# A change to a kernel

A Trainium2 kernel in raw Bass. Each change is traced through the code before it is run; then its result is given, and at the end why.

## The inputs

From the reference program:

~~~python
kernel_name = 'mk_vit_tower_d1_tok_img512_r4_b901d8'
~~~

The reference program's inputs, by name, type and shape:

~~~text
x: float32 [4, 3, 224, 224]
L0_tok_W: float32 [128, 48]
L0_tok_b: float32 [128]
L0_tok_cls: float32 [1, 1, 128]
L0_attn_Wq: float32 [128, 128]
L0_attn_bq: float32 [128]
L0_attn_Wk: float32 [128, 128]
L0_attn_bk: float32 [128]
L0_attn_Wv: float32 [128, 128]
L0_attn_bv: float32 [128]
L0_attn_Wa: float32 [1, 128]
L0_attn_ba: float32 [1]
L0_attn_Wb: float32 [1, 128]
L0_attn_bb: float32 [1]
L0_attn_cwq: float32 [128, 1, 4]
L0_attn_cbq: float32 [128]
L0_attn_cwk: float32 [128, 1, 4]
L0_attn_cbk: float32 [128]
L0_attn_cwv: float32 [128, 1, 4]
L0_attn_cbv: float32 [128]
L0_attn_norm_w: float32 [128]
L0_attn_Wg: float32 [128, 128]
L0_attn_bg: float32 [128]
L0_attn_Wo: float32 [128, 128]
L0_attn_bo: float32 [128]
L0_ffn_gfc1_w: float32 [128, 128]
L0_ffn_gfc1_b: float32 [128]
L0_ffn_gfc2_w: float32 [8, 128]
L0_ffn_gfc2_b: float32 [8]
L0_ffn_W1: float32 [512, 128]
L0_ffn_b1: float32 [512]
L0_ffn_W2: float32 [128, 512]
L0_ffn_b2: float32 [128]
L0_ffn_ln_g: float32 [128]
L0_ffn_ln_b: float32 [128]
L0_ffn_tv_W1: float32 [8, 512, 128]
L0_ffn_tv_b1: float32 [8, 512]
L0_ffn_tv_W2: float32 [8, 128, 512]
L0_ffn_tv_b2: float32 [8, 128]
L0_ffn_tv_ln_g: float32 [8, 128]
L0_ffn_tv_ln_b: float32 [8, 128]
~~~

## The kernel

This version passes the check below. Parts that the changes do not touch are left out, as marked.

~~~python
import concourse.bass as bass
from concourse import mybir
from contextlib import ExitStack
F32 = mybir.dt.float32
ALU = mybir.AluOpType
ACT = mybir.ActivationFunctionType
AX = mybir.AxisListType
NB = 4
IMG, PATCH = 224, 4
GRID = IMG // PATCH
TOK = GRID * GRID + 1
D = 128
C = 128
STEPS = -(-TOK // C)
LAST = TOK - C * (STEPS - 1)
PIX = 3 * PATCH * PATCH
KX = PIX + 3
TAPS = 4
HIST = TAPS - 1
MASKED = (1, 2, 3, 4)
SUB = 32
# ... lines 22 to 31 left out
def need(engine, semaphore, value):
    if not isinstance(value, int) or value > 0:
        engine.wait_ge(semaphore, value)
def apart(engine):
    engine.nop(nofuse=True)
def vit_tower(nc, x, tok_WT, tok_b, tok_cls, projections, biases, taps_kvq, norm_w, WoT, bo, gfc1_wT, gfc1_b, gfc2_wT, gfc2_b, W1, b1, W2, b2, ln_g, ln_b,
              tv_W1, tv_b1, tv_W2, tv_b2, tv_ln_g, tv_ln_b, out):
    ctx = ExitStack()
    with ctx:
        def sb(name, shape, dt=F32):
            return ctx.enter_context(nc.sbuf_tensor(name, shape, dt))
        def sem(name):
            return ctx.enter_context(nc.semaphore(name))
        ident = sb("ident", [D, D])
# ... lines 46 to 50 left out
        ones = sb("ones", [D, D])
        half_neg = sb("half_neg", [D, 4])
        half_pos = sb("half_pos", [D, 4])
        euler = sb("euler", [D, 8])
# ... lines 55 to 57 left out
        Wo_T = sb("Wo_T", [D, D])
        gfc1_T = sb("gfc1_T", [D, D])
        gfc1_bc = sb("gfc1_bc", [D, 1])
        bo_rows = sb("bo_rows", [D, D])
# ... lines 62 to 68 stand in the diff
            offset[0] += n
            t = work[:, at:at + n]
            if len(shape) == 2:
                return t.rearrange("p (a c) -> p a c", a=shape[0])
            if len(shape) == 3:
                return t.rearrange("p (a b c) -> p a b c", a=shape[0], b=shape[1])
            return t
        xt = [tile(NB * C, NB, C) for _ in range(2)]
# ... lines 77 to 88 stand in the diff
        kd = [tile(NB * D, NB, D) for _ in range(2)]
        vt = [tile(NB * D, NB, D) for _ in range(2)]
        prologue_end = offset[0]
        newblk = {k: tile(NB * SUB, NB, SUB) for k in range(1, 5)}
        N5 = tile(NB * 32, NB, 32)
        N6 = tile(NB * 64, NB, 64)
        pairs = tile(NB * SUB // 2, NB, SUB // 2)
        Xd = [tile(NB * SUB, NB, SUB) for _ in range(2)]
        Yd = [tile(NB * SUB, NB, SUB) for _ in range(2)]
        X = [tile(NB * C, NB, C) for _ in range(2)]
        Y = tile(NB * 64, NB, 64)
        state = tile(NB * D, NB, D)
# ... lines 101 to 107 left out
        og = tile(NB * D, NB, D)
        ogT = tile(NB * D, NB, D)
        hn = tile(NB * D, NB, D)
        hnT = tile(NB * D, NB, D)
        relu_h = tile(NB * D, NB, D)
        attention_end = offset[0]
        stats1 = sb("stats1", [D, NB, 6])
        mv1 = sb("mv1", [D, NB, 2])
        var1e = sb("var1e", [D, NB])
        rstd1 = sb("rstd1", [D, NB])
        logit = sb("logit", [D, 8])
        expo = sb("expo", [D, 8])
# ... lines 120 to 125 left out
        rk2 = sb("rk2", [D, NB])
        cneg = sb("cneg", [D, NB])
        knorm = sb("knorm", [D, NB])
# ... lines 129 to 136 stand in the diff
        stats2 = sb("stats2", [D, NB, 6])
        mv2 = sb("mv2", [D, NB, 2])
        var2e = sb("var2e", [D, NB])
# ... lines 140 to 146 stand in the diff
            return t[:, 0:NB * 32].rearrange("p (b c) -> p b c", b=NB)
        def by64(t):
            return t[:, 0:NB * 64].rearrange("p (b c) -> p b c", b=NB)
        PRO = 7000
        pro = work[:, prologue_start:prologue_start + PRO]
# ... lines 152 to 171 left out
        xt_in = [sem("xt_in0"), sem("xt_in1")]
# ... lines 173 to 182 left out
        h0_ps = sem("h0_ps")
        h0_kept = sem("h0_kept")
        stats1_done = sem("stats1_done")
# ... lines 186 to 193 stand in the diff
        kvg_ps = sem("kvg_ps")
        kvg_ready = sem("kvg_ready")
        logit_ready = sem("logit_ready")
        expo_ready = sem("expo_ready")
        expo1_ready = sem("expo1_ready")
        ab_ready = sem("ab_ready")
        ab0_ready = sem("ab0_ready")
        q_ps = sem("q_ps")
# ... lines 202 to 206 left out
        glast_ready = sem("glast_ready")
# ... lines 208 to 211 left out
        knorm_ready = sem("knorm_ready")
        vsum_ready = sem("vsum_ready")
        vmean_ready = sem("vmean_ready")
        vt_ready = sem("vt_ready")
        cdecay_ready = sem("cdecay_ready")
        kd_ready = sem("kd_ready")
        kk_ps = sem("kk_ps")
        kq_ps = sem("kq_ps")
        B_ready = sem("B_ready")
        P_ready = sem("P_ready")
# ... lines 222 to 230 stand in the diff
        Y5ps_done = sem("Y5ps_done")
        pairs_ready = sem("pairs_ready")
        X_ready = sem("X_ready")
        Y_ready = sem("Y_ready")
        Y5_ready = sem("Y5_ready")
        X5_ready = sem("X5_ready")
# ... lines 237 to 239 left out
        Rn_ready = sem("Rn_ready")
# ... lines 241 to 245 left out
        o_ready = sem("o_ready")
        dm_ps = sem("dm_ps")
        state_ready = sem("state_ready")
# ... lines 249 to 253 left out
        ogT_ready = sem("ogT_ready")
        wo_ps = sem("wo_ps")
# ... lines 256 to 262 left out
        hnT_ready = sem("hnT_ready")
        gf_ps = sem("gf_ps")
        relu_ready = sem("relu_ready")
        hn_out = sem("hn_out")
        hnT_out = sem("hnT_out")
        def sub(r):
            return slice(SUB * r, SUB * (r + 1))
        def on(j, lag):
            return not isinstance(j, int) or 0 <= j + lag < STEPS
        first, last = -2, STEPS + 1
# ... lines 273 to 276 left out
        LE, LF, LI, LC, LH = 2, 1, 0, -1, -2
# ... lines 278 to 293 left out
        ffn = make_ffn(nc, ctx, sb, sem, work, locals())
        @block.sync
        def _(sp):
            sp.wait_ge(We_zero, 1)
            for dst, src in embedding:
                sp.dma_start(dst, src).then_inc(we_in, 16)
            for dst, src in weights_early[0::2]:
                sp.dma_start(dst, src).then_inc(w_in, 16)
            ffn["load"](sp)
            def body(j, par):
                s = j + LE + 1
                if 2 <= s < STEPS:
                    sp.wait_ge(xs_ready, s - 1)
                    sp.dma_start(xt[s % 2][0:KX], x[:, :, s * C:(s + 1) * C]).then_inc(xt_in[s % 2], 16)
                if 0 <= j - TV_FROM < NE:
                    ffn["load_tv"](sp, j - TV_FROM)
                if on(j, LH):
# ... lines 311 to 318 stand in the diff
        def _(act):
            for s in (0, 1):
                act.dma_start(xt[s][0:KX], x[:, :, s * C:(s + 1) * C]).then_inc(xt_in[s], 16)
            for dst, src in weights_early[1::2]:
                act.dma_start(dst, src).then_inc(w_in, 16)
            def body(j, par):
                p = 1 - par
                def kvg_out(b):
                    if on(j, LF):
# ... lines 328 to 335 left out
                        if b == NB - 1:
                            ins.then_inc(logit_ready, 1)
                        nc.scalar.activation(kvg[s % 3][:, b, :], bank[4 - b % 2][:, 0:384], ACT.Silu).then_inc(kvg_ready, 1)
                kvg_out(0)
                kvg_out(1)
                if on(j, LC):
# ... lines 342 to 344 left out
                    nc.scalar.copy(Zn, by4(bank[5])).then_inc(Zn_ready, 1)
                    nc.scalar.copy(Xd[p], ident32[:, :].unsqueeze(1).broadcast_to([D, NB, SUB])).then_inc(X_reset, 1)
# ... lines 347 to 356 left out
                if on(j, LF):
# ... lines 358 to 363 left out
                    act.wait_ge(q_ps, s + 1)
                    need(act, qm_ps, s - 1)
                    nc.scalar.activation(qT[p], by4(bank[4]), ACT.Silu).then_inc(qT_ready, 1)
# ... lines 367 to 370 left out
                    ins.then_inc(ssq_ready, 1)
                    act.wait_ge(kT_ps, s + 1)
                    nc.scalar.copy(kT[p], by4(bank[3])).then_inc(kT_ready, 1)
                if on(j, LC):
                    s = j + LC
                    act.wait_ge(o_ready, s + 1)
                    need(act, ovar_ready, s)
                    for b in range(NB):
                        ins = nc.scalar.activation(sq_o[:, b, :], o[:, b, :], ACT.Square, accum_out=so2[:, b:b + 1])
                    ins.then_inc(so2_ready, 1)
                if on(j, LH):
                    s = j + LH
                    act.wait_ge(hnT_ps, s + 1)
# ... lines 384 to 400 stand in the diff
                    s = j + LF
                    act.wait_ge(decay_ready, s + 1)
                    act.wait_ge(cneg_ready, s + 1)
                    need(act, P_ready, s)
                    need(act, kd_ready, s)
# ... lines 406 to 419 stand in the diff
                    nc.scalar.copy(X[par][0:64, :, 64:128], by64(X_ps)[0:64]).then_inc(X6_ready, 1)
                if on(j, LC):
# ... lines 422 to 434 stand in the diff
        def _(pool):
            nc.gpsimd.memset(ones[:, :], 1.0).then_inc(ones_set, 1)
# ... lines 437 to 439 left out
            nc.gpsimd.memset(euler[:, :], 2.718281828459045).then_inc(ones_set, 1)
            pool.wait_ge(ones_set, 3)
            nc.gpsimd.affine_select(out=ident[:, :], in_=ones[:, :], pattern=[[-1, D]], compare_op=ALU.is_equal,
                                    fill=0.0, base=0, channel_multiplier=1).then_inc(con, 1)
            pool.wait_ge(con, 1)
            nc.gpsimd.affine_select(out=not_first[:, :], in_=ones[:, 0:NB], pattern=[[0, NB]], compare_op=ALU.is_gt,
# ... lines 446 to 452 stand in the diff
                                        compare_op=ALU.is_equal, fill=0.0, base=-low, channel_multiplier=1)
                nc.gpsimd.affine_select(out=t[:, 64:128], in_=ones[0:TAPS, 0:64], pattern=[[0, 64]],
                                        compare_op=ALU.is_equal, fill=0.0, base=-high, channel_multiplier=1)
            nc.gpsimd.affine_select(out=onehot2.rearrange("p (h c) -> p h c", h=2), in_=ones[0:1, :].rearrange("p (h c) -> p h c", h=2),
                                    pattern=[[0, 2], [1, 64]], compare_op=ALU.is_equal, fill=0.0, base=-(PIX + 1), channel_multiplier=0)
            nc.gpsimd.affine_select(out=onehot1, in_=ones[0:1, :], pattern=[[1, D]],
                                    compare_op=ALU.is_equal, fill=0.0, base=-(PIX + 1), channel_multiplier=0).then_inc(con, 1)
# ... lines 460 to 475 left out
            def body(j, par):
                p = 1 - par
                if on(j, LE):
                    s = j + LE
                    if s > 0:
                        pool.wait_ge(xs_ready, s)
# ... lines 482 to 484 left out
                        nc.gpsimd.tensor_copy(xs[par][0:KX, :, 0:HIST], xs[p][0:KX, :, C:XW]).then_inc(hist_ready, 1)
                    else:
                        nc.gpsimd.memset(xs[par][0:KX, :, 0:HIST], 0.0).then_inc(hist_ready, 1)
                if on(j, LH):
# ... lines 489 to 491 left out
                    apart(pool)
                    nc.gpsimd.tensor_scalar(var2e[:, :], mv2[:, :, 1], EPS, None, ALU.add).then_inc(var2e_ready, 1)
# ... lines 494 to 504 stand in the diff
                    need(pool, rstd1_ready, s)
# ... lines 506 to 518 stand in the diff
                    need(pool, og_ready, NB * s)
                    nc.gpsimd.tensor_tensor(oscale[:, :], ovar[:, :], half_neg[:, :], ALU.pow).then_inc(oscale_ready, 1)
                if on(j, LF):
                    s = j + LF
                    pool.wait_ge(kn2_ready, s + 1)
                    need(pool, vt_ready, s)
                    nc.gpsimd.tensor_tensor(knorm[:, :], kn2[:, :], half_pos[:, :], ALU.pow).then_inc(knorm_ready, 1)
# ... lines 526 to 530 left out
        def _(dve):
# ... lines 532 to 546 left out
            def fold_weights():
                dve.wait_ge(con, 2)
                dve.wait_ge(zeroed, 1)
                step_done(nc.vector.tensor_reduce(ident32[:, :], ident[:, :].rearrange("p (r c) -> p c r", r=SUBS), AX.X, ALU.add))
                for t in Xd:
                    nc.vector.tensor_copy(t, ident32[:, :].unsqueeze(1).broadcast_to([D, NB, SUB]))
                dve.wait_ge(we_in, 16 * len(embedding))
                dve.wait_ge(w_in, W_IN)
                step_done(nc.vector.tensor_reduce(wsum[0:KX, :], We[0:KX, :], AX.X, ALU.add))
                step_done(nc.vector.tensor_scalar(wmean[0:KX, :], wsum[0:KX, :], 1.0 / D, None, ALU.mult))
                step_done(nc.vector.tensor_scalar(Wc[0:KX, :], We[0:KX, :], wmean[0:KX, :], None, ALU.subtract))
                step_done(nc.vector.tensor_scalar(Wo_T[:, :], nat[:, 0, :], nw_col, None, ALU.mult))
                step_done(nc.vector.tensor_copy(gfc1_T[:, :], nat[:, 1, :]))
                dve.wait_ge(pro_pe, 1)
                step_done(nc.vector.tensor_copy(WcT.rearrange("p (h c) -> p h c", h=2)[:, :, 0:KX],
                                                bank[3][:, 0:KX].unsqueeze(1).broadcast_to([D, 2, KX])))
                dve.wait_ge(pro_pe, 2)
                step_done(nc.vector.tensor_copy(fold[:, 0:512], bank[5][:, :]))
                step_done(nc.vector.tensor_copy(fold[:, 512:514], bank[6][:, 0:2]))
                for dst, taps in ((SA, bank[0]), (SB, bank[4])):
                    step_done(nc.vector.tensor_tensor(dst[:, 0:256], taps[:, 0:256], fold[:, 0:256], ALU.mult))
                    dst_q = dst[:, 386:514] if dst is SA else dst[:, 384:512]
                    step_done(nc.vector.tensor_tensor(dst_q, taps[:, 256:384], fold[:, 384:512], ALU.mult))
                step_done(nc.vector.tensor_tensor(SA[:, 0:256], bank[2][:, 0:256], SA[:, 0:256], ALU.add))
                step_done(nc.vector.tensor_tensor(SA[:, 386:514], bank[2][:, 256:384], SA[:, 386:514], ALU.add))
                nc.vector.memset(SA[64:128, 256:386], 0.0)
                nc.vector.tensor_copy(SA[0:64, 256:384], fold[0:64, 256:384])
                step_done(nc.vector.tensor_copy(SA[0:64, 384:386], fold[0:64, 512:514]))
                assert done[0] == DVE_PRO
            def sub_masks():
                dve.wait_ge(con, 2 + 2 * len(MASKED))
                nc.vector.memset(masks32[:, :, :], 0.0).then_inc(masks32_zero, 1)
                dve.wait_ge(masks32_zero, 1)
                for i, k in enumerate(MASKED):
                    m = 1 << k
                    nc.vector.tensor_reduce(masks32[:, i, :].rearrange("p (n h m) -> p n h m", h=2, m=m)[:, :, 0, :],
                                            masks[:, i, :].rearrange("p (r n m) -> p n m r", r=SUBS, m=m), AX.X, ALU.add).then_inc(masks32_set, 1)
                dve.wait_ge(masks32_set, len(MASKED))
            def body(j, par):
                p = 1 - par
                def new_blocks(k):
                    if not on(j, LI):
                        return
                    s = j + LI
# ... lines 591 to 597 stand in the diff
                        ins.then_inc(blk_ready, 1)
                    else:
                        nc.vector.tensor_tensor(newblk[k], by32(blk_ps), masks32[:, MASKED.index(k), :].unsqueeze(1).broadcast_to([D, NB, SUB]),
                                                ALU.mult).then_inc(blk_ready, 1)
                def grow(k):
# ... lines 603 to 606 left out
                    nc.vector.tensor_tensor(Xd[par], by32(X_ps), Xd[par], ALU.add).then_inc(X_ready, 1)
                    dve.wait_ge(X_ready, 5 * s + k + 1)
                    nc.vector.transpose(Yd[par].rearrange("p b c -> p (b c)"), Xd[par].rearrange("p b c -> p (b c)")).then_inc(Y_ready, 1)
                if on(j, LH):
                    s = j + LH
                    h = h1buf[:, :, bass.ds(s, 1), :].rearrange("p b s c -> p b (s c)")
                    dve.wait_ge(wo_ps, s + 1)
                    dve.wait_ge(h0_kept, s + 1)
                    nc.vector.tensor_tensor(h, by4(bank[6]), h, ALU.add).then_inc(h1_ready, 1)
                new_blocks(1)
                if on(j, LC):
                    s = j + LC
                    dve.wait_ge(km_ps, s + 1)
                    dve.wait_ge(gs_ready, s + 1)
                    dve.wait_ge(vt_ready, s + 1)
                    need(dve, z_ps, s)
                    for b in range(NB):
                        ins = nc.vector.scalar_tensor_tensor(Rn[:, b, :], by4(bank[5])[:, b, :], gs[p][:, b:b + 1], vt[p][:, b, :],
                                                             ALU.mult, ALU.subtract)
# ... lines 626 to 637 stand in the diff
                    h = h1buf[:, :, bass.ds(s, 1), :].rearrange("p b s c -> p b (s c)")
                    dve.wait_ge(h1_ready, s + 1)
                    need(dve, mv2_ready, s)
                    apart(dve)
# ... lines 642 to 650 left out
                new_blocks(2)
                if on(j, LI):
                    s = j + LI
                    dve.wait_ge(kvg_ready, NB * (s + 1))
# ... lines 655 to 677 stand in the diff
                    h = h1buf[:, :, bass.ds(s, 1), :].rearrange("p b s c -> p b (s c)")
                    dve.wait_ge(mv2_ready, s + 1)
# ... lines 680 to 682 left out
                    for b in range(NB):
                        ins = nc.vector.tensor_scalar(hn[:, b, :], h[:, b, :], mv2[:, b, 0:1], rstd2[:, b:b + 1],
# ... lines 685 to 718 stand in the diff
                    dve.wait_ge(pz_ps, s + 1)
                    dve.wait_ge(QMs_ready, s + 1)
# ... lines 721 to 733 stand in the diff
                    nc.vector.tensor_copy(glast[:, NB:2 * NB], ab[0:1, 0:NB])
                    nc.vector.tensor_tensor(glast[:, 0:NB], decay[0:1, :, C - 1], ab[0:1, 0:NB], ALU.mult).then_inc(glast_ready, 1)
                if on(j, LC):
# ... lines 737 to 739 left out
                    nc.vector.scalar_tensor_tensor(ovar[:, :], so2[:, :], 1.0 / D, qn2e[p][:, :], ALU.mult, ALU.add).then_inc(ovar_ready, 1)
                if on(j, LF):
# ... lines 742 to 750 left out
                    need(dve, cdecay_ready, s)
                    nc.vector.scalar_tensor_tensor(cneg[:, :], rk2[:, :], -1.0, ab[:, 4:8], ALU.mult, ALU.mult).then_inc(cneg_ready, 1)
                if on(j, LC):
# ... lines 754 to 760 stand in the diff
                    s = j + LF
                    dve.wait_ge(ssq_ready, s + 1)
                    need(dve, ovar_ready, s - 1)
                    nc.vector.tensor_scalar(qn2e[p][:, :], ssq[:, :], 1e-24, EPS, ALU.max, ALU.mult).then_inc(qn2_ready, 1)
                new_blocks(6)
                if on(j, LC):
# ... lines 767 to 770 left out
                    for b in range(NB):
                        nc.vector.scalar_tensor_tensor(og[:, b, :], o[:, b, :], oscale[:, b:b + 1], kvg[s % 3][:, b, 2 * D:3 * D],
                                                             ALU.mult, ALU.mult).then_inc(og_ready, 1)
                if on(j, LF):
                    s = j + LF
                    dve.wait_ge(kk_ps, s + 1)
                    dve.wait_ge(cdecay_ready, s + 1)
                    need(dve, blk_ps_done, 6 * (s - 1))
                    nc.vector.tensor_tensor(Bm[p], by4(bank[4]), cdecay, ALU.mult).then_inc(B_ready, 1)
                    dve.wait_ge(B_ready, s + 1)
                    for r in range(SUBS):
                        ins = nc.vector.tensor_tensor(pairs[sub(r)], Bm[p][sub(r), :, SUB * r + 1:SUB * (r + 1):2],
                                                      ident32[sub(r), 0:SUB:2].unsqueeze(1).broadcast_to([SUB, NB, SUB // 2]), ALU.mult)
                    ins.then_inc(pairs_ready, 1)
                    dve.wait_ge(pairs_ready, s + 1)
                    need(dve, X_reset, s - 1)
# ... lines 787 to 803 stand in the diff
                    need(dve, pz_ps, s - 1)
                    nc.vector.tensor_tensor(Pm[p], by4(bank[3]), cdecay, ALU.mult).then_inc(P_ready, 1)
# ... lines 806 to 808 left out
        def _(pe):
            mm = nc.tensor.matmul
            tr = nc.tensor.transpose
# ... lines 812 to 814 left out
            def fold_weights():
                pe.wait_ge(w_in, W_IN)
                mm(bank[0][:, 0:384], selA, cwT, start=True, stop=True)
                mm(bank[4][:, 0:384], selB, cwT, start=True, stop=True)
                mm(bank[2][:, 0:384], onehot1, cb_row[:, 0:384], start=True, stop=True)
                pe.wait_ge(pro_dve, 4)
                tr(bank[3][:, 0:D], Wc, ident[:, :]).then_inc(pro_pe, 1)
                pe.wait_ge(pro_dve, 7)
                mm(bank[5][:, :], WcT, rhs_all[:, 0:512], start=True, stop=False)
                mm(bank[5][:, :], onehot2, bias_row[:, 0:512], start=False, stop=True)
                mm(bank[6][:, 0:2], WcT, rhs_all[:, 512:514], start=True, stop=False)
                mm(bank[6][:, 0:2], onehot2, bias_row[:, 512:514], start=False, stop=True).then_inc(pro_pe, 1)
                pe.wait_ge(pro_dve, DVE_PRO)
                pe.wait_ge(con, 2 + 2 * len(MASKED))
            def body(j, par):
                p = 1 - par
                F_, I_, C_, H_, E_ = on(j, LF), on(j, LI), on(j, LC), on(j, LH), on(j, LE)
                s1, s0, c, h, e = j + LF, j + LI, j + LC, j + LH, j + LE
                def level_blocks(k):
                    if not I_:
                        return
# ... lines 836 to 842 stand in the diff
                    apart(pe)
                    for b in range(NB):
                        if k < 5:
                            for r in range(SUBS):
                                ins = mm(by32(blk_ps)[sub(r), b], Bm[par][sub(r), b, sub(r)], Yd[par][sub(r), b, :], start=True, stop=True)
                        elif k == 5:
                            for r in (0, 64):
# ... lines 850 to 856 stand in the diff
                        return
# ... lines 858 to 863 stand in the diff
                            pe.wait_ge(ssq_ready, s1 + 1)
                            apart(pe)
                        for b in range(NB):
                            ins = mm(by32(bank[1])[32:64, b], Xd[par][32:64, b, :], N5[32:64, b, :], start=True, stop=True)
# ... lines 868 to 879 left out
                def kvg_rows(b):
                    t = bank[4 - b % 2]
                    mm(t[:, 0:386], xs[p][:, b, HIST:XW], SA[:, 0:386], start=True, stop=False)
# ... lines 883 to 892 stand in the diff
                    pe.wait_ge(xs_shifted, s1 + 1)
                    need(pe, B_ready, s1)
# ... lines 895 to 899 left out
                if C_:
                    pe.wait_ge(Rn_ready, c + 1)
                    pe.wait_ge(X6_ready, c + 1)
                    for b in range(NB):
                        ins = mm(by4(bank[5])[:, b, :], X[p][:, b, :], Rn[:, b, :], start=True, stop=True)
                    ins.then_inc(z_ps, 1)
# ... lines 906 to 912 stand in the diff
                level_update(2)
                if F_:
                    pe.wait_ge(kvg_ready, NB * s1 + 1)
# ... lines 916 to 922 left out
                if F_:
                    pe.wait_ge(kvg_ready, NB * s1 + 2)
                    kvg_rows(3)
                level_update(3)
                if F_:
                    pe.wait_ge(kvg_ready, NB * s1 + 3)
                    mm(bank[4][:, :], SA[:, 386:514], xs[p][:, :, HIST:XW], start=True, stop=False)
                    mm(bank[4][:, :], SB[:, 384:512], xs[p][:, :, 1:1 + C], start=False, stop=True).then_inc(q_ps, 1)
# ... lines 931 to 961 left out
                if H_:
                    pe.wait_ge(hn_ready, h + 1)
                    if C_:
                        pe.wait_ge(o_ready, c + 1)
# ... lines 966 to 969 left out
                if F_:
                    pe.wait_ge(kT_ready, s1 + 1)
                    pe.wait_ge(qT_ready, s1 + 1)
# ... lines 973 to 980 left out
                if H_:
                    pe.wait_ge(hnT_ready, h + 1)
                    if I_:
                        pe.wait_ge(Y5_ready, s0 + 1)
# ... lines 985 to 1023 stand in the diff
    bank, h1buf, ones = A["bank"], A["h1buf"], A["ones"]
    by4 = A["by4"]
# ... lines 1026 to 1029 left out
    at = [0]
    def tile(*shape):
        n = 1
        for k in shape:
            n *= k
        t = work[:, at[0]:at[0] + n]
        at[0] += n
        if len(shape) == 2:
            t = t.rearrange("p (a c) -> p a c", a=shape[0])
        if len(shape) == 3:
            t = t.rearrange("p (a b c) -> p a b c", a=shape[0], b=shape[1])
        return t
# ... lines 1042 to 1200 left out
        nc.vector.tensor_reduce(gh[:, :], A["gate_sums"][:, :, :].rearrange("p s b -> p b s"), AX.X, ALU.add).then_inc(gh_sum, 1)
# ... lines 1202 to 1243 left out
    def scalar(act):
# ... lines 1245 to 1248 left out
        def normed(u):
# ... lines 1250 to 1252 left out
            for t in range(GROUP):
                ins = nc.scalar.activation(nrm[par][:, t, :], res[par][:, t, :], ACT.Identity,
                                           bias=fsh[par][:, t:t + 1], scale=frs[par][:, t:t + 1])
# ... lines 1256 to 1304 left out
    def tensor(pe):
        mm = nc.tensor.matmul
# ... lines 1307 to 1390 left out
~~~

## The check

Each version is built for the chip and then run in the instruction-level simulator with its race detector on. The run must end, and the outputs must be finite and agree with the reference within bounds. A version can fail by a data race, a semaphore race, a deadlock, NaN or inf, wrong values, a read of memory that it has not written, or a refusal by the build. The simulator fills memory that was never written with NaN and refuses most reads of bytes that still belong to an earlier tile.

## Change 1, to the kernel above

~~~diff
--- before.py
+++ after.py
@@ -62,7 +62,9 @@
         h1buf = sb("h1buf", [D, NB, STEPS, C])
         hn_dram = nc.dram_tensor("hn_kept", (NB, D, STEPS, C), F32).ap()
         hnT_dram = nc.dram_tensor("hnT_kept", (NB, D, STEPS, C), F32).ap()
-        work = sb("work", [D, 25420])
+        r_dram = nc.dram_tensor("r_kept", (STEPS, NB, C), F32).ap()
+        g_dram = nc.dram_tensor("g_kept", (STEPS, NB * C + 2 * NB), F32).ap()
+        work = sb("work", [D, 25736])
         offset = [0]
         def tile(n, *shape):
             at = offset[0]
@@ -77,12 +79,14 @@
         XW = HIST + C
         xs = [tile(NB * XW, NB, XW) for _ in range(2)]
         streams_end = offset[0]
-        rmat = tile(NB * KX, NB, KX)
+        rrows = tile(NB * C, NB, C)
         prologue_start = offset[0]
         kvg = [tile(NB * 3 * D, NB, 3 * D) for _ in range(3)]
         kT = [tile(NB * D, NB, D) for _ in range(2)]
         qT = [tile(NB * D, NB, D) for _ in range(2)]
-        decay = tile(NB * C, NB, C)
+        decay_g = tile(NB * C + 2 * NB)
+        decay = decay_g[:, 0:NB * C].rearrange("p (b c) -> p b c", b=NB)
+        glast = decay_g[0:1, NB * C:NB * C + 2 * NB]
         cdecay = tile(NB * C, NB, C)
         Bm = [tile(NB * C, NB, C) for _ in range(2)]
         Pm = [tile(NB * C, NB, C) for _ in range(2)]
@@ -129,8 +133,8 @@
         vsum = sb("vsum", [D, NB])
         vmean = sb("vmean", [D, NB])
         qn2e = [sb(f"qn2e{i}", [D, NB]) for i in range(2)]
-        glast = sb("glast", [1, 2 * NB])
-        gs = [sb(f"gs{i}", [D, 12]) for i in range(2)]
+        gs = [sb(f"gs{i}", [D, NB]) for i in range(2)]
+        g_raw = [sb(f"g_raw{i}", [D, 3 * NB]) for i in range(2)]
         so2 = sb("so2", [D, NB])
         ovar = sb("ovar", [D, NB])
         oscale = sb("oscale", [D, NB])
@@ -140,7 +144,7 @@
         rstd2 = sb("rstd2", [D, NB])
         gate_sums = sb("gate_sums", [D, STEPS, NB])
         bank = [ctx.enter_context(nc.psum_tensor(f"bank{i}", [D, 512], F32)) for i in range(8)]
-        blk_ps, X_ps, small_ps = bank[0][:, 0:256], bank[0][:, 256:512], bank[7]
+        blk_ps, X_ps = bank[0][:, 0:256], bank[0][:, 256:512]
         def by4(t):
             return t[:, :].rearrange("p (b c) -> p b c", b=NB)
         def by32(t):
@@ -186,8 +190,9 @@
         mv1_ready = sem("mv1_ready")
         var1e_ready = sem("var1e_ready")
         rstd1_ready = sem("rstd1_ready")
-        rmat_ready = sem("rmat_ready")
-        rb_ps = sem("rb_ps")
+        r_out = sem("r_out")
+        rrows_set = sem("rrows_set")
+        rrows_in = sem("rrows_in")
         hist_ready = sem("hist_ready")
         xs_ready = sem("xs_ready")
         xs_shifted = sem("xs_shifted")
@@ -222,9 +227,11 @@
         qrows_ps = sem("qrows_ps")
         ssq_ready = sem("ssq_ready")
         qn2_ready = sem("qn2_ready")
-        g_ps = sem("g_ps")
+        g_out = sem("g_out")
+        g_in = [sem("g_in0"), sem("g_in1")]
         gs_ready = sem("gs_ready")
-        alpha0_kept = sem("alpha0_kept")
+        Yd_kept = sem("Yd_kept")
+        Xd_kept = sem("Xd_kept")
         blk_ps_done = sem("blk_ps_done")
         blk_ready = sem("blk_ready")
         Xps_done = sem("Xps_done")
@@ -311,8 +318,29 @@
                     s = j + LH
                     sp.wait_ge(hn_ready, s + 1)
                     sp.dma_start(hn_dram[:, :, bass.ds(s, 1), :].rearrange("b p s c -> p b (s c)"), hn).then_inc(hn_out, 16)
+                if on(j, LE):
+                    s = j + LE
+                    sp.wait_ge(rstd1_ready, s + 1)
+                    sp.dma_start(r_dram[s].rearrange("b t -> t b"), rstd1[:, :], allow_slow_non_contiguous=True).then_inc(r_out, 16)
+                    sp.wait_ge(r_out, 16 * (s + 1))
+                    if s == 0:
+                        sp.wait_ge(rrows_set, 1)
+                    need(sp, xs_ready, s)
+                    sp.dma_start(rrows[0:PIX + 1], r_dram[s].partition_broadcast(PIX + 1)).then_inc(rrows_in, 16)
+                    sp.dma_start(rrows[PIX + 2:KX], r_dram[s:s + 1]).then_inc(rrows_in, 16)
+                if on(j, LH):
+                    s = j + LH
                     sp.wait_ge(hnT_ready, s + 1)
                     sp.dma_start(hnT_dram[:, :, bass.ds(s, 1), :].rearrange("b p s c -> p b (s c)"), hnT).then_inc(hnT_out, 16)
+                if on(j, LF):
+                    s = j + LF
+                    sp.wait_ge(glast_ready, s + 1)
+                    sp.dma_start(g_dram[s:s + 1, :], decay_g[0:1, :]).then_inc(g_out, 16)
+                    sp.wait_ge(g_out, 16 * (s + 1))
+                    need(sp, gs_ready, s - 1)
+                    need(sp, state_ready, s - 1)
+                    sp.dma_start(g_raw[s % 2][:, 0:NB], g_dram[s, 0:NB * C].rearrange("(b t) -> t b", b=NB), allow_slow_non_contiguous=True).then_inc(g_in[s % 2], 16)
+                    sp.dma_start(g_raw[s % 2][:, NB:3 * NB], g_dram[s, NB * C:NB * C + 2 * NB].partition_broadcast(D)).then_inc(g_in[s % 2], 16)
             iterations(body)
             ffn["sync"](sp)
         @block.scalar
@@ -384,17 +412,18 @@
                     need(act, gf_ps, s)
                     need(act, hnT_out, 16 * s)
                     nc.scalar.copy(hnT, by4(bank[6])).then_inc(hnT_ready, 1)
+                if on(j, LE):
+                    s = j + LE
+                    act.wait_ge(hist_ready, s + 1)
+                    act.wait_ge(xs_ready, s + 1)
+                    need(act, q_ps, s - 1)
+                    nc.scalar.copy(xs[par][64:64 + KX, :, 1:XW], xs[par][0:KX, :, 0:XW - 1]).then_inc(xs_shifted, 1)
                 if on(j, LI):
                     s = j + LI
-                    act.wait_ge(Y_ready, 5 * (s + 1))
-                    for r in (0, 1):
-                        nc.scalar.copy(Y[sub(r), :, sub(r)], Yd[par][sub(r)])
-                    for r in (2, 3, 0, 1):
-                        nc.scalar.copy(X[par][sub(r), :, sub(r)], Xd[par][sub(r)])
                     act.wait_ge(Y5ps_done, s + 1)
                     nc.scalar.copy(Y[32:64, :, 0:32], by32(bank[1])[32:64]).then_inc(Y5_ready, 1)
                     act.wait_ge(Xps_done, 6 * s + 5)
-                    for r in (0, 64):
+                    for r in (64, 0):
                         ins = nc.scalar.copy(X[par][r:r + 32, :, r + 32:r + 64], by32(X_ps)[r:r + 32])
                     ins.then_inc(X5_ready, 1)
                 if on(j, LF):
@@ -406,14 +435,6 @@
                     for b in range(NB):
                         ins = nc.scalar.activation(cdecay[:, b, :], decay[:, b, :], ACT.Copy, scale=cneg[:, b:b + 1])
                     ins.then_inc(cdecay_ready, 1)
-                if on(j, LH):
-                    s = j + LH
-                    act.wait_ge(gf_ps, s + 1)
-                    n = LAST if s == STEPS - 1 else C
-                    for b in range(NB):
-                        ins = nc.scalar.activation(relu_h[:, b, 0:n], by4(bank[1])[:, b, 0:n], ACT.Relu, bias=gfc1_bc[:, 0:1],
-                                                   accum_out=gate_sums[:, s, b:b + 1])
-                    ins.then_inc(relu_ready, 1)
                 if on(j, LI):
                     s = j + LI
                     act.wait_ge(Xps_done, 6 * s + 6)
@@ -422,13 +443,15 @@
                     s = j + LC
                     act.wait_ge(ogT_ps, s + 1)
                     need(act, wo_ps, s)
-                    nc.scalar.copy(ogT, by4(bank[5])).then_inc(ogT_ready, 1)
-                if on(j, LE):
-                    s = j + LE
-                    act.wait_ge(hist_ready, s + 1)
-                    act.wait_ge(xs_ready, s + 1)
-                    need(act, q_ps, s - 1)
-                    nc.scalar.copy(xs[par][64:64 + KX, :, 1:XW], xs[par][0:KX, :, 0:XW - 1]).then_inc(xs_shifted, 1)
+                    nc.scalar.copy(ogT, by4(bank[7])).then_inc(ogT_ready, 1)
+                if on(j, LH):
+                    s = j + LH
+                    act.wait_ge(gf_ps, s + 1)
+                    n = LAST if s == STEPS - 1 else C
+                    for b in range(NB):
+                        ins = nc.scalar.activation(relu_h[:, b, 0:n], by4(bank[1])[:, b, 0:n], ACT.Relu, bias=gfc1_bc[:, 0:1],
+                                                   accum_out=gate_sums[:, s, b:b + 1])
+                    ins.then_inc(relu_ready, 1)
             iterations(body)
             ffn["scalar"](act)
         @block.gpsimd
@@ -446,7 +469,7 @@
                                     fill=0.0, base=0, channel_multiplier=1)
             for b in range(NB):
                 nc.gpsimd.tensor_copy(ident4[:, b, :], ident[:, :])
-            nc.gpsimd.memset(rmat[:, :, PIX + 1:PIX + 2], 1.0)
+            nc.gpsimd.memset(rrows, 1.0).then_inc(rrows_set, 1)
             sel = ((selA, 3, 2), (selB, 1, 0))
             for t, low, high in sel:
                 nc.gpsimd.affine_select(out=t[:, 0:64], in_=ones[0:TAPS, 0:64], pattern=[[0, 64]],
@@ -494,11 +517,6 @@
                     pool.wait_ge(var2e_ready, s + 1)
                     need(pool, hn_ready, s)
                     nc.gpsimd.tensor_tensor(rstd2[:, :], var2e[:, :], half_neg[:, :], ALU.pow).then_inc(rstd2_ready, 1)
-                if on(j, LF):
-                    s = j + LF
-                    pool.wait_ge(logit_ready, s + 1)
-                    need(pool, expo1_ready, s)
-                    nc.gpsimd.tensor_tensor(expo[:, :], euler[:, :], logit[:, :], ALU.pow).then_inc(expo_ready, 1)
                 if on(j, LE):
                     s = j + LE
                     pool.wait_ge(mv1_ready, s + 1)
@@ -506,13 +524,23 @@
                     apart(pool)
                     nc.gpsimd.tensor_scalar(var1e[:, :], mv1[:, :, 1], EPS, None, ALU.add).then_inc(var1e_ready, 1)
                     pool.wait_ge(var1e_ready, s + 1)
-                    need(pool, rmat_ready, 2 * s)
+                    need(pool, r_out, 16 * s)
                     nc.gpsimd.tensor_tensor(rstd1[:, :], var1e[:, :], half_neg[:, :], ALU.pow).then_inc(rstd1_ready, 1)
-                    pool.wait_ge(rstd1_ready, s + 1)
-                    need(pool, rb_ps, s)
-                    apart(pool)
-                    nc.gpsimd.tensor_copy(rmat[:, :, 0:PIX + 1], rstd1[:, :].unsqueeze(2).broadcast_to([D, NB, PIX + 1])).then_inc(rmat_ready, 1)
-                    nc.gpsimd.tensor_copy(rmat[:, :, PIX + 2:KX], rstd1[:, :].unsqueeze(2)).then_inc(rmat_ready, 1)
+                if on(j, LF):
+                    s = j + LF
+                    pool.wait_ge(logit_ready, s + 1)
+                    need(pool, expo1_ready, s)
+                    nc.gpsimd.tensor_tensor(expo[:, :], euler[:, :], logit[:, :], ALU.pow).then_inc(expo_ready, 1)
+                if on(j, LI):
+                    s = j + LI
+                    pool.wait_ge(Y_ready, 5 * (s + 1))
+                    for r in (0, 1):
+                        ins = nc.gpsimd.tensor_copy(Y[sub(r), :, sub(r)], Yd[par][sub(r)])
+                    ins.then_inc(Yd_kept, 1)
+                    for r in (2, 3, 0, 1):
+                        ins = nc.gpsimd.tensor_copy(X[par][sub(r), :, sub(r)], Xd[par][sub(r)])
+                    ins.then_inc(Xd_kept, 1)
+                    pool.wait_ge(Xd_kept, s + 1)
                 if on(j, LC):
                     s = j + LC
                     pool.wait_ge(ovar_ready, s + 1)
@@ -591,7 +619,7 @@
                     dve.wait_ge(blk_ps_done, 6 * s + k)
                     need(dve, Xps_done, 6 * (s - 1) + k)
                     if k == 6:
-                        nc.vector.tensor_copy(N6[64:128], by64(blk_ps)[64:128]).then_inc(blk_ready, 1)
+                        nc.vector.tensor_copy(N6[64:128], by64(bank[7])[64:128]).then_inc(blk_ready, 1)
                     elif k == 5:
                         for r in (32, 96):
                             ins = nc.vector.tensor_copy(N5[r:r + 32], by32(blk_ps)[r:r + 32])
@@ -626,12 +654,9 @@
                     ins.then_inc(Rn_ready, 1)
                 if on(j, LI):
                     s = j + LI
-                    dve.wait_ge(g_ps, s + 1)
-                    need(dve, state_ready, s - 1)
+                    dve.wait_ge(g_in[par], 32 * (s // 2 + 1))
                     need(dve, QMs_ready, s - 1)
-                    nc.vector.tensor_copy(gs[par][:, 4:12], small_ps[:, 20:28]).then_inc(alpha0_kept, 1)
-                    dve.wait_ge(alpha0_kept, s + 1)
-                    nc.vector.tensor_tensor(gs[par][:, 0:4], small_ps[:, 16:20], gs[par][:, 8:12], ALU.mult).then_inc(gs_ready, 1)
+                    nc.vector.tensor_tensor(gs[par][:, :], g_raw[par][:, 0:NB], g_raw[par][:, 2 * NB:3 * NB], ALU.mult).then_inc(gs_ready, 1)
                 grow(1)
                 if on(j, LH):
                     s = j + LH
@@ -655,23 +680,22 @@
                     need(dve, vmean_ready, s)
                     nc.vector.tensor_reduce(vsum[:, :], kvg[s % 3][:, :, D:2 * D], AX.X, ALU.add).then_inc(vsum_ready, 1)
                 grow(2)
-                if on(j, LI):
-                    s = j + LI
-                    dve.wait_ge(cdecay_ready, s + 1)
-                    need(dve, dm_ps, s - 1)
-                    for b in range(NB):
-                        ins = nc.vector.tensor_scalar(kd[par][:, b, :], kvg[s % 3][:, b, 0:D], cdecay[:, b, C - 1:C], None, ALU.mult)
-                    ins.then_inc(kd_ready, 1)
-                    dve.wait_ge(vsum_ready, s + 1)
-                    need(dve, vt_ready, s)
-                    nc.vector.tensor_scalar(vmean[:, :], vsum[:, :], 1.0 / D, None, ALU.mult).then_inc(vmean_ready, 1)
-                    dve.wait_ge(knorm_ready, s + 1)
-                    dve.wait_ge(vmean_ready, s + 1)
-                    need(dve, Rn_ready, s - 1)
-                    for b in range(NB):
-                        ins = nc.vector.tensor_scalar(vt[par][:, b, :], kvg[s % 3][:, b, D:2 * D], vmean[:, b:b + 1], knorm[:, b:b + 1],
-                                                      ALU.subtract, ALU.mult)
-                    ins.then_inc(vt_ready, 1)
+                if on(j, LE):
+                    s = j + LE
+                    dve.wait_ge(h0_ps, s + 1)
+                    need(dve, mv1_ready, s)
+                    apart(dve)
+                    for b in range(NB):
+                        ins = nc.vector.bn_stats(stats1[:, b, :], by4(bank[1])[:, b, :])
+                    ins.then_inc(stats1_done, 1)
+                    h = h1buf[:, :, bass.ds(s, 1), :].rearrange("p b s c -> p b (s c)")
+                    nc.vector.tensor_tensor(h, by4(bank[1]), bo_rows[:, :].unsqueeze(1).broadcast_to([D, NB, D]), ALU.add).then_inc(h0_kept, 1)
+                    dve.wait_ge(stats1_done, s + 1)
+                    need(dve, var1e_ready, s)
+                    apart(dve)
+                    for b in range(NB):
+                        ins = nc.vector.bn_aggr(mv1[:, b, :], stats1[:, b, :])
+                    ins.then_inc(mv1_ready, 1)
                 new_blocks(3)
                 if on(j, LH):
                     s = j + LH
@@ -685,34 +709,37 @@
                                                       ALU.subtract, ALU.mult)
                     ins.then_inc(hn_ready, 1)
                 grow(3)
-                if on(j, LE):
-                    s = j + LE
-                    dve.wait_ge(h0_ps, s + 1)
-                    need(dve, mv1_ready, s)
-                    apart(dve)
-                    for b in range(NB):
-                        ins = nc.vector.bn_stats(stats1[:, b, :], by4(bank[1])[:, b, :])
-                    ins.then_inc(stats1_done, 1)
-                    h = h1buf[:, :, bass.ds(s, 1), :].rearrange("p b s c -> p b (s c)")
-                    nc.vector.tensor_tensor(h, by4(bank[1]), bo_rows[:, :].unsqueeze(1).broadcast_to([D, NB, D]), ALU.add).then_inc(h0_kept, 1)
-                    dve.wait_ge(stats1_done, s + 1)
-                    need(dve, var1e_ready, s)
-                    apart(dve)
-                    for b in range(NB):
-                        ins = nc.vector.bn_aggr(mv1[:, b, :], stats1[:, b, :])
-                    ins.then_inc(mv1_ready, 1)
-                new_blocks(4)
                 if on(j, LF):
                     s = j + LF
                     dve.wait_ge(expo_ready, s + 1)
                     need(dve, ab_ready, s)
                     nc.vector.tensor_scalar(expo1[:, :], expo[:, :], 1.0, None, ALU.add).then_inc(expo1_ready, 1)
                     dve.wait_ge(expo1_ready, s + 1)
-                    need(dve, g_ps, s)
+                    need(dve, glast_ready, s)
                     nc.vector.reciprocal(ab[:, :], expo1[:, :]).then_inc(ab_ready, 1)
                     dve.wait_ge(ab_ready, s + 1)
                     need(dve, alpha_ps, s)
                     nc.vector.tensor_tensor(ab0[:, :], ab[:, 0:NB], not_first[:, :], ALU.mult).then_inc(ab0_ready, 1)
+                if on(j, LI):
+                    s = j + LI
+                    dve.wait_ge(cdecay_ready, s + 1)
+                    need(dve, dm_ps, s - 1)
+                    for b in range(NB):
+                        ins = nc.vector.tensor_scalar(kd[par][:, b, :], kvg[s % 3][:, b, 0:D], cdecay[:, b, C - 1:C], None, ALU.mult)
+                    ins.then_inc(kd_ready, 1)
+                new_blocks(4)
+                if on(j, LI):
+                    s = j + LI
+                    dve.wait_ge(vsum_ready, s + 1)
+                    need(dve, vt_ready, s)
+                    nc.vector.tensor_scalar(vmean[:, :], vsum[:, :], 1.0 / D, None, ALU.mult).then_inc(vmean_ready, 1)
+                    dve.wait_ge(knorm_ready, s + 1)
+                    dve.wait_ge(vmean_ready, s + 1)
+                    need(dve, Rn_ready, s - 1)
+                    for b in range(NB):
+                        ins = nc.vector.tensor_scalar(vt[par][:, b, :], kvg[s % 3][:, b, D:2 * D], vmean[:, b:b + 1], knorm[:, b:b + 1],
+                                                      ALU.subtract, ALU.mult)
+                    ins.then_inc(vt_ready, 1)
                 grow(4)
                 if on(j, LC):
                     s = j + LC
@@ -721,13 +748,23 @@
                     need(dve, og_ready, NB * s)
                     need(dve, so2_ready, s)
                     nc.vector.tensor_tensor(o, by4(bank[6]), QMs, ALU.add).then_inc(o_ready, 1)
+                if isinstance(j, int) and j == first:
+                    fold_weights()
+                    sub_masks()
+                if on(j, LE):
+                    s = j + LE
+                    dve.wait_ge(rrows_in, 32 * (s + 1))
+                    dve.wait_ge(xt_in[par], 16 * (s // 2 + 1))
+                    need(dve, q_ps, s - 1)
+                    need(dve, hist_ready, s)
+                    nc.vector.tensor_tensor(xs[par][0:KX, :, HIST:XW], rrows[0:KX], xt[par][0:KX, :, :],
+                                            ALU.mult).then_inc(xs_ready, 1)
                 new_blocks(5)
                 if on(j, LF):
                     s = j + LF
                     dve.wait_ge(alpha_ps, s + 1)
-                    need(dve, g_ps, s)
+                    need(dve, g_out, 16 * s)
                     need(dve, cdecay_ready, s)
-                    need(dve, glast_ready, s)
                     nc.vector.tensor_tensor_scan(decay.rearrange("p b c -> p (b c)"), bank[2][:, :],
                                                  ident4[:, :, :].rearrange("p b c -> p (b c)"), 0.0, ALU.mult, ALU.add).then_inc(decay_ready, 1)
                     dve.wait_ge(decay_ready, s + 1)
@@ -754,7 +791,7 @@
                     s = j + LC
                     dve.wait_ge(dm_ps, s + 1)
                     for b in range(NB):
-                        ins = nc.vector.scalar_tensor_tensor(state[:, b, :], state[:, b, :], gs[p][:, 4 + b:5 + b], by4(bank[5])[:, b, :],
+                        ins = nc.vector.scalar_tensor_tensor(state[:, b, :], state[:, b, :], g_raw[p][:, NB + b:NB + b + 1], by4(bank[5])[:, b, :],
                                                              ALU.mult, ALU.add)
                     ins.then_inc(state_ready, 1)
                 if on(j, LF):
@@ -787,17 +824,6 @@
                     nc.vector.tensor_tensor(Xd[p][:, :, 1:SUB:2], Xd[p][:, :, 1:SUB:2], pairs, ALU.add).then_inc(X_ready, 1)
                     dve.wait_ge(X_ready, 5 * s + 1)
                     nc.vector.transpose(Yd[p].rearrange("p b c -> p (b c)"), Xd[p].rearrange("p b c -> p (b c)")).then_inc(Y_ready, 1)
-                if isinstance(j, int) and j == first:
-                    fold_weights()
-                    sub_masks()
-                if on(j, LE):
-                    s = j + LE
-                    dve.wait_ge(rb_ps, s + 1)
-                    dve.wait_ge(xt_in[par], 16 * (s // 2 + 1))
-                    need(dve, q_ps, s - 1)
-                    need(dve, hist_ready, s)
-                    nc.vector.tensor_tensor(xs[par][0:KX, :, HIST:XW], by4(bank[1])[0:KX], xt[par][0:KX, :, :],
-                                            ALU.mult).then_inc(xs_ready, 1)
                 if on(j, LF):
                     s = j + LF
                     dve.wait_ge(kq_ps, s + 1)
@@ -836,7 +862,10 @@
                     if k <= 5:
                         pe.wait_ge(Y_ready, 5 * s0 + k)
                     else:
-                        pe.wait_ge(X5_ready, s0 + 1)
+                        pe.wait_ge(Yd_kept, s0 + 1)
+                        pe.wait_ge(Y5_ready, s0 + 1)
+                        if C_:
+                            need(pe, ogT_ready, c)
                     need(pe, blk_ready, 6 * s0 + k - 1)
                     if k == 1:
                         need(pe, X6_ready, s0)
@@ -850,7 +879,7 @@
                                 ins = mm(by32(blk_ps)[r + 32:r + 64, b], Bm[par][r:r + 32, b, r + 32:r + 64],
                                          Yd[par][r:r + 32, b, :], start=True, stop=True)
                         else:
-                            ins = mm(by64(blk_ps)[64:128, b], Bm[par][0:64, b, 64:128], Y[0:64, b, :], start=True, stop=True)
+                            ins = mm(by64(bank[7])[64:128, b], Bm[par][0:64, b, 64:128], Y[0:64, b, :], start=True, stop=True)
                     ins.then_inc(blk_ps_done, 1)
                 def level_update(k):
                     if not I_:
@@ -858,6 +887,7 @@
                     pe.wait_ge(blk_ready, 6 * s0 + k)
                     if k == 6:
                         pe.wait_ge(X5_ready, s0 + 1)
+                        pe.wait_ge(Xd_kept, s0 + 1)
                     apart(pe)
                     if k == 5:
                         if F_:
@@ -883,10 +913,16 @@
                     mm(t[:, 0:256], xs[p][:, b, 1:1 + C], SB[:, 0:256], start=False, stop=True).then_inc(kvg_ps, 1)
                 if C_:
                     need(pe, state_ready, c)
-                    need(pe, ogT_ready, c)
                     for b in range(NB):
                         ins = mm(by4(bank[5])[:, b, :], kT[p][:, b, :], state[:, b, :], start=True, stop=True)
                     ins.then_inc(km_ps, 1)
+                if H_:
+                    pe.wait_ge(ogT_ready, h + 1)
+                    need(pe, hnT_ready, h)
+                    need(pe, o_ready, h + 1)
+                    for b in range(NB):
+                        ins = mm(by4(bank[6])[:, b, :], ogT[:, b, :], Wo_T[:, :], start=True, stop=True)
+                    ins.then_inc(wo_ps, 1)
                 level_blocks(1)
                 if F_:
                     pe.wait_ge(xs_ready, s1 + 1)
@@ -906,7 +942,9 @@
                 level_blocks(2)
                 if E_:
                     pe.wait_ge(xt_in[par], 16 * (e // 2 + 1))
-                    need(pe, xs_ready, e)
+                    need(pe, relu_ready, h)
+                    if C_:
+                        need(pe, ssq_ready, c + 1)
                     for b in range(NB):
                         ins = mm(by4(bank[1])[:, b, :], xt[par][0:KX, b, :], We[0:KX, :], start=True, stop=True)
                     ins.then_inc(h0_ps, 1)
@@ -985,39 +1023,15 @@
                     mm(bank[1][:, :], gfc1_T[:, :], hnT.rearrange("p b c -> p (b c)"), start=True, stop=True).then_inc(gf_ps, 1)
                 level_update(6)
                 if C_:
-                    pe.wait_ge(state_ready, c + 1)
+                    need(pe, ogT_ready, c)
+                    if I_:
+                        pe.wait_ge(blk_ready, 6 * (s0 + 1))
                     for b in range(NB):
                         pe.wait_ge(og_ready, NB * c + b + 1)
-                        ins = tr(by4(bank[5])[:, b, :], og[:, b, :], ident[:, :])
+                        ins = tr(by4(bank[7])[:, b, :], og[:, b, :], ident[:, :])
                     ins.then_inc(ogT_ps, 1)
                 if isinstance(j, int) and j == first:
                     fold_weights()
-                if E_:
-                    pe.wait_ge(rmat_ready, 2 * (e + 1))
-                    pe.wait_ge(h0_kept, e + 1)
-                    need(pe, relu_ready, h + 1)
-                    if F_:
-                        pe.wait_ge(ssq_ready, s1 + 1)
-                    need(pe, Y5_ready, s0 + 1)
-                    apart(pe)
-                    for b in range(NB):
-                        ins = tr(by4(bank[1])[0:KX, b, :], rmat[:, b, :], ident[:, :])
-                    ins.then_inc(rb_ps, 1)
-                if F_:
-                    pe.wait_ge(glast_ready, s1 + 1)
-                    pe.wait_ge(ab_ready, s1 + 1)
-                    need(pe, gs_ready, s1)
-                    apart(pe)
-                    for b in range(NB):
-                        tr(small_ps[:, 16 + b:17 + b], decay[0:1, b, :], ident[0:1, 0:1])
-                    mm(small_ps[:, 20:28], ones[0:1, :], glast[:, :], start=True, stop=True).then_inc(g_ps, 1)
-                if C_:
-                    pe.wait_ge(ogT_ready, c + 1)
-                    need(pe, hnT_ready, h + 1)
-                    pe.wait_ge(o_ready, c + 1)
-                    for b in range(NB):
-                        ins = mm(by4(bank[6])[:, b, :], ogT[:, b, :], Wo_T[:, :], start=True, stop=True)
-                    ins.then_inc(wo_ps, 1)
             iterations(body)
             ffn["tensor"](pe)
 def make_ffn(nc, ctx, sb, sem, work, A):
~~~

### Trace

1. Hunks, in order.
   - Adds DRAM `r_dram` and `g_dram`; `work` grows from 25420 to 25736.
   - `rmat` (4·51=204) becomes `rrows` (512); `decay` and `glast` share `decay_g` (520).
   - `gs` shrinks to 4 columns; `g_raw[2]` has 12. `small_ps` goes.
   - Semaphores `rmat_ready`, `rb_ps`, `g_ps`, `alpha0_kept` go; `r_out`, `rrows_set`, `rrows_in`, `g_out`, `g_in[2]`, `Yd_kept`, `Xd_kept` come.
   - SP: round trips for r and g.
   - ACT: xs shift earlier, diagonal copies removed, relu last, ogT read from `bank[7]`.
   - Pool: `rrows` memset, expo after rstd1, diagonal copies added.
   - DVE: N6 from `bank[7]`; gs from `g_raw`; h0 statistics earlier; kd and vt later; fold and xs before `new_blocks(5)`.
   - PE: level 6 and ogT in `bank[7]`, wo at the next iteration's start, rb and g blocks removed.

2. Space and shapes. 308 + 8 = 316 = 25736 − 25420, so the tiles fit `work` as before. The full SBUF total cannot be formed; growth is about 1.3 KB. `r_dram[s]` as "t b" is [128,4], matching `rstd1`. The broadcast is [49,4,128] into `rrows[0:49]`; `rrows[50:51]` takes [1,4,128]. Row 49 = PIX+1 keeps 1.0. The g reads are [128,4] and [128,8]. Every DMA endpoint is SBUF or DRAM, and SBUF partitions step through dim 0.

3. Values of g. Old `gs[0:4]` was decay times `glast[4:8]`. Now `g_raw[:, 0:NB]` times `g_raw[:, 2*NB:3*NB]`, where columns 8:12 are `glast[4:8]`. The state factor `NB + b` is `glast[b]`. Same numbers.

4. r round trip. At s=0 SP waits `rstd1_ready` 1, writes, waits `r_out` 16, waits `rrows_set`, then issues two reads; DVE waits 32. At s=1 the reads need `xs_ready` 1, and that multiply itself waited for 32, so increments of two steps never mix. At s=24 the wait is 800 = 50·16. Overwriting `rstd1` needs `r_out` 16·s. The DRAM write is waited for in full before the read, as the Trainium skill's DMA page asks of a dependent DMA.

5. g round trip. SP waits `glast_ready` s+1; the DVE writes of decay row 0 and both glast halves precede it in the DVE stream, and the scan's completion was waited for. The next scan needs `g_out` 16·s. Refilling `g_raw[s%2]` needs `gs_ready` s−1 and `state_ready` s−1, the two readers of step s−2. `g_in[0]` sees 32 at s=0 and 64 at s=2, and s=2 is issued only after gs of step 0 consumed 32. State at step c reads data whose `g_in` DVE waited for an iteration earlier. Closed.

6. `ab` loses the `g_ps` wait. Does PE still read the old value? Any PE reading for alpha ends before `alpha_ps`, which the scan waits for, and the scan precedes glast; `need(dve, glast_ready, s)` closes it.

7. Pool diagonal copies. Overwriting `Y` needs level 6 of s−1 finished: `Y_ready` 5(s+1) follows `new_blocks` waits on `blk_ps_done`. Overwriting `X[par]` needs z of s−2: DVE passed `need(dve, z_ps, s)` with c=s−1 before grow(4). Readers: level_blocks(6) waits `Yd_kept` and `Y5_ready`; level_update(6) waits `X5_ready` and `Xd_kept`; z follows on PE.
   Could ACT reset `Xd[par]` while Pool reads? ACT waits `Xps_done` 6s+6, which PE reaches only after `Xd_kept`, and resets next iteration. `Yd` for s+2 is rewritten after `X_reset` s+1, hence also after. Pool increments sit on the last copy; each core takes its instructions in order and an instruction completes only when all eight cores finish (GPSIMD page), so that increment covers earlier copies.

8. Bank 7. At j=0 C_ is false and no ogT exists. At j=5 level_blocks(6) needs `ogT_ready` 4, the count after step 3's ACT read. DVE reads bank 7 into N6; ogT waits `blk_ready` 6(s0+1). At j=25 I_ is false and `ogT_ready` c guards. Level 6 no longer waits `X5_ready`, but it writes bank 7 while ACT reads bank 0, so no collision arises. Left-out uses of bank 7 cannot be checked.

9. Bank 1, the most weakened guard. h0 in iteration j needs `relu_ready` h and `ssq_ready` c+1 = j, whereas iteration j−1's ssq brings the count to j+1. Is that read still open? For j=0, C_ is false, so there is no such wait. PE has, however, passed `pe.wait_ge(xs_shifted, s1 + 1)`; that shift ran on ACT in iteration j−1 after ssq, and ACT's queue is FIFO. Closed.
   DVE's read of the previous h0: `xs_ready` s1+1 comes after `h0_kept` in DVE order; at j=−1 `DVE_PRO` covers it too. Y5's read is covered by level_blocks(6) waiting `Y5_ready`.
   Without E_ (j=23), does qrows meet relu? `kvg_ready` 4·s1+1 comes from ACT after the previous relu. At j=24, F_ is false and Y5 writes bank 1: `blk_ready` for k=5 follows DVE's `pz_ps` wait. That PE product should need this iteration's Zn, copied by ACT after relu; its PE lines are left out.

10. Banks 5 and 6. ogT left bank 5, so km needs only state. wo for h waits `ogT_ready` h+1 for its operand, and `hnT_ready` h and `o_ready` h+1 for earlier bank 6 readers. The later o write's guard against DVE's h1 read is in omitted lines; wo and that DVE read keep their counts. The last wo is h=24 at j=26, equal to `last`.

11. Moves that weaken `xs_ready`. It no longer implies decay, qn2 or B. Bank 2: alpha needs `ab0_ready`, later than the previous scan. ssq and logit overwrites at j=0: kvg rows need `B_ready`, after qn2 and expo1. kvg slot reuse after og: ACT waited `ogT_ps`, which needs `og_ready`. kd and vt finish before their next-iteration readers; cdecay still needs `kd_ready`. The left-out hist waits are untouched.

12. Cycle search, j=−2. PE h0, DVE mv1, Pool rstd1, SP `rrows` run through. DVE fold meets PE fold, then xs, ACT shift. No cycle.
    Middle j. The SP order is hn, r, hnT, g. DVE's xs needs hn and r, and both precede it. The hnT wait comes after the `rrows` reads. `g_in` for step j comes from SP's iteration j−1, whose state wait is met by DVE in j−1. ACT's shift waits for xs, which precedes `new_blocks(5)` and so Y5. Pool expo precedes its Y wait, while DVE needs expo before grow(4). knorm for step j came one iteration earlier. No cycle is found.

13. Weighing. No certain or possible fault is shown. The riskiest new access is h0's write to bank 1 with a short ssq count, closed by the `xs_shifted` wait. Residual doubt lies in omitted waits that may have leaned on the removed rb or g blocks, and in the SBUF total. The forecast is a pass.

Verdict before the run: it passes the check (chance of passing: 81 in 100).

### Result

The version passed the check. It also gave the right result on a Trainium2 chip.

## Why change 1 passed

A near version failed with a data race:

~~~text
RaceCondition: Serialization hazard (Pool instruction with Q7 core 0 reading SBUF partitions 32-47 then Pool instruction with Q7 core 2 reading SBUF partitions 32-47): the earlier instruction is Pool instruction #49 and engine Pool is only synchronized with Pool instructions through #43 when the current instruction issues; two Q7 cores both reading, or both writing, the same 16 SBUF partitions at the same time can corrupt data and hang the Pool engine (seen on trn2 hardware). Make the Pool engine wait for the earlier instruction's completion before it issues the current one.
Earlier instruction:
[cut]
~~~

From that version to this one:

~~~diff
--- before.py
+++ after.py
@@ -339,5 +339,5 @@
                     sp.wait_ge(g_out, 16 * (s + 1))
                     need(sp, gs_ready, s - 1)
-                    need(sp, state_ready, s - 2)
+                    need(sp, state_ready, s - 1)
                     sp.dma_start(g_raw[s % 2][:, 0:NB], g_dram[s, 0:NB * C].rearrange("(b t) -> t b", b=NB), allow_slow_non_contiguous=True).then_inc(g_in[s % 2], 16)
                     sp.dma_start(g_raw[s % 2][:, NB:3 * NB], g_dram[s, NB * C:NB * C + 2 * NB].partition_broadcast(D)).then_inc(g_in[s % 2], 16)
@@ -541,4 +541,5 @@
                         ins = nc.gpsimd.tensor_copy(X[par][sub(r), :, sub(r)], Xd[par][sub(r)])
                     ins.then_inc(Xd_kept, 1)
+                    pool.wait_ge(Xd_kept, s + 1)
                 if on(j, LC):
                     s = j + LC
~~~

The riskiest change moves the diagonal copies from ACT to Pool. By the message's rule, two Q7 cores both reading, or both writing, the same 16 partitions at once can corrupt data and hang Pool.

Cores count from the operand's start. A copy from `Xd[par][sub(1)]` starts at 32, so core 0 reads 32-47; an operand starting at 0 gives those partitions to core 2. The six copies do not conflict among themselves. Before them, `pool.wait_ge(Y_ready, 5 * (s + 1))` shows the full-width `expo` finished, since DVE consumes it before `grow(4)`. After them stands `pool.wait_ge(Xd_kept, s + 1)`.

The near version lacks that wait. Its message has Pool synchronized through #43 and names #49: six instructions, which fits two `Y` and four `X` copies. The earlier one is likely the last `X` copy. The later one is likely the `knorm` power at j=0, where the C branch is off; the cut message does not name it.

The other differing line corrects `state_ready` from s−2 to s−1. The state update of step s−2, which reads the same `g_raw` slot, brings the count to s−1. This message does not concern it, and its effect alone is not run.

The trace in hindsight. The forecast was right, but no step reached the hazard that broke the near version. Step 7 came closest: it handled data order around the copies and never asked which cores share partitions with the next full-width Pool instruction, nor quoted the wait after them. Step 5 did close the near version's other difference, with the right count `state_ready` s−1. Steps 8, 9, 10 and 11 lean partly on left-out lines; step 9's "should need this iteration's Zn" is a guess. The pass settles the doubts about SBUF space and omitted waits for the simulator run, and the chip gave the right result.

To carry over. When partition-sliced copies move to Pool, count the Q7 cores from each operand's start partition and check for a completion wait between them and the neighbouring full-width Pool instructions, before and after, even when no data passes between them.
